# A change to a kernel

A Trainium2 kernel in raw Bass. Each change is traced through the code before it is run; then its result is given, and at the end why.

## The inputs

From the reference program:

~~~python
kernel_name = 'mk_seq_preln_d2_jaxref_r8_6f1332'
~~~

The reference program's inputs, by name, type and shape:

~~~text
L0_attn_x: float32 [16, 256, 128]
L0_attn_w_qkv: float32 [384, 128]
L0_attn_w_o: float32 [128, 128]
L0_ffn_wf: float32 [128, 128]
L0_ffn_uf: float32 [128, 128]
L0_ffn_bf: float32 [128]
L0_ffn_wi: float32 [128, 128]
L0_ffn_ui: float32 [128, 128]
L0_ffn_bi: float32 [128]
L0_ffn_wc: float32 [128, 128]
L0_ffn_uc: float32 [128, 128]
L0_ffn_bc: float32 [128]
L0_ffn_wo: float32 [128, 128]
L0_ffn_uo: float32 [128, 128]
L0_ffn_bo: float32 [128]
L0_ffn_in_c: float32 [128]
L1_attn_Wq: float32 [128, 128]
L1_attn_Wk: float32 [128, 128]
L1_attn_Wv: float32 [128, 128]
L1_attn_Wo: float32 [128, 128]
L1_ffn_gate_w: float32 [64, 128]
L1_ffn_gate_bias: float32 [64]
L1_ffn_We_gate: float32 [64, 128, 64]
L1_ffn_We_up: float32 [64, 128, 64]
L1_ffn_We_down: float32 [64, 64, 128]
L1_ffn_Ws_gate: float32 [128, 64]
L1_ffn_Ws_up: float32 [128, 64]
L1_ffn_Ws_down: float32 [64, 128]
~~~

## The kernel

This version passes the check below. Parts that the changes do not touch are left out, as marked.

~~~python
import concourse.bass as bass
from concourse import mybir
from concourse.alu_op_type import AluOpType as ALU
from contextlib import ExitStack
F32 = mybir.dt.float32
F32R = mybir.dt.float32r
BF16 = mybir.dt.bfloat16
F16 = mybir.dt.float16
ACT = mybir.ActivationFunctionType
AX = mybir.AxisListType
P = 128
B, S, D = 16, 256, 128
TILES = B * S // P
HEADS, HD = 16, 8
GROUPS = 4
NE, FF = 64, 64
PAIRS = NE // 2
UNITS = PAIRS + 1
STAGE_UNITS = 3
CHUNK = 512
CHUNKS = B * S // CHUNK
EPS = 1e-5
STATS = TILES + 6
BIG = 3e38
SCALE = float(D) ** -0.5
ROUTED_SCALE = 2.5
LOW = 4096.0
WF, WI, WC, WO, WV1, GW, WV0, WO0, UF, UI, UC, UO, WO1, WQ, WK = range(15)
SPLIT = 6
C_ID, C_POS, C_QLO, C_KLO, C_TRI, C_END = 0, 128, 640, 641, 642, 706
def begins(b):
    return isinstance(b, int) and b == 0
class Chain:
    def __init__(self, eng, sem):
        self.eng, self.sem, self.base, self.n = eng, sem, 0, 0
    def at(self, base):
        self.base, self.n = base, 0
    def did(self, ins):
        ins.then_inc(self.sem, 1)
        self.n += 1
    def settle(self, back=0):
        self.eng.wait_ge(self.sem, self.base + self.n - back)
def two_layers(nc, x, small, vec, gate_bias, gu, wd, cf32, cbf, cf16, out):
    ctx = ExitStack()
    with ctx:
        def sb(name, shape, dt=F32):
            return ctx.enter_context(nc.sbuf_tensor(name, shape, dt))
        def sem(name):
            return ctx.enter_context(nc.semaphore(name))
        X = sb("X", [P, TILES * D])
        YHI = sb("YHI", [P, B * S], F32R)
        YLO = sb("YLO", [P, B * S], F32R)
        GUH = sb("GUH", [P, UNITS * 256], F32R)
        GUL = sb("GUL", [P, UNITS * 256], F32R)
        WD = sb("WD", [P, UNITS * 128])
        W = sb("W", [P, 15 * 128])
        WH = sb("WH", [P, SPLIT * 128], F32R)
        WL = sb("WL", [P, SPLIT * 128], F32R)
        WQK = [[sb(f"W{m}S{part}", [P, HEADS * 32], F32R) for part in "hl"] for m in "qk"]
        VEC = sb("VEC", [P, 5])
        BIAS = sb("BIAS", [P, NE])
        CF = sb("CF", [P, C_END])
        CB = sb("CB", [P, 256], BF16)
        SEL = sb("SEL", [P, PAIRS * 128 + 128], F16)
        CWT = sb("CWT", [P, B * S], F16)
        IDR = sb("IDR", [P, P], F32R)
        ONES = sb("ONES", [P, P])
        EPST = sb("EPST", [P, TILES])
        MV = sb("MV", [P, TILES * 2])
        RS = sb("RS", [P, TILES])
        BN = sb("BN", [P, TILES * 6])
        NMR = sb("NMR", [P, TILES])
        COLS = sb("COLS", [P, 3 * B])
        BUF = sb("BUF", [P, 3072])
        ROT = sb("ROT", [P, 1024])
        VP = sb("VP", [P, 2 * 2 * HEADS * 32])
        US = sb("US", [P, S])
        OH2 = sb("OH2", [P, 2 * D])
        OHS = sb("OHS", [P, 2 * 2 * D])
        OT = sb("OT", [P, S])
        RD = sb("RD", [P, 2 * 4])
        NOTE = sb("NOTE", [P, 1])
        M2T = sb("M2T", [P, S], F32R)
        MX = sb("MX", [P, 2 * 4])
        ident = CF[:, C_ID:C_ID + 128]
        pos = CF[:, C_POS:C_POS + 512]
        ident_bf = CB[:, 0:128]
        causal = CB[:, 128:256]
        ident_h = SEL[:, PAIRS * 128:PAIRS * 128 + 128]
        def w(n):
            return W[:, n * 128:(n + 1) * 128]
        def wh(n):
            return WH[:, n * 128:(n + 1) * 128]
        def wl(n):
            return WL[:, n * 128:(n + 1) * 128]
        PA = ctx.enter_context(nc.psum_tensor("PA", [P, 512], F32))
        PS = ctx.enter_context(nc.psum_tensor("PS", [P, 1536], F32))
        PT = ctx.enter_context(nc.psum_tensor("PT", [P, 1536], F32))
        PB = ctx.enter_context(nc.psum_tensor("PB", [P, 512], F32))
# ... lines 100 to 125 left out
        t_norm, t_tr, t_hi, t_lo, v_mm, v_cp = (sem(n) for n in ("t_norm", "t_tr", "t_hi", "t_lo", "v_mm", "v_cp"))
        zeroed = sem("zeroed")
        km = [sem(f"km{g}") for g in range(GROUPS)]
        qk_mm, qk_pos, qk_hi, stack, s_mm, s_max, m_neg, m_tr, q_shift = (
            sem(n) for n in ("qk_mm", "qk_pos", "qk_hi", "stack", "s_mm", "s_max", "m_neg", "m_tr", "q_shift"))
        st_mm, prob, masked, pv_mm, u_cp, u_tr, u_rec, o_norm = (
            sem(n) for n in ("st_mm", "prob", "masked", "pv_mm", "u_cp", "u_tr", "u_rec", "o_norm"))
        o_tr, o_cp, o_mm, x3_done = (sem(n) for n in ("o_tr", "o_cp", "o_mm", "x3_done"))
# ... lines 134 to 138 left out
        KM = [YLO[:, g * 1024:(g + 1) * 1024] for g in range(GROUPS)]
        QKS = [YHI[:, g * 512:(g + 1) * 512] for g in range(GROUPS)]
        QS = [QKS[g][:, 0:256] for g in range(GROUPS)]
        Q2 = [YHI[:, 2048 + p * 256:2304 + p * 256] for p in range(2)]
        HM = [YHI[:, 2560 + p * 512:3072 + p * 512] for p in range(2)]
        TH = YHI[:, 3584:3840]
        TL = YHI[:, 3840:4096]
        MTP = PS[:, 1024:1280]
        M2 = M2T[:, :]
        QKF = [ROT[:, p * 512:(p + 1) * 512] for p in range(2)]
        PR = [BUF[:, p * 1536:(p + 1) * 1536] for p in range(2)]
        VPB = [VP[:, p * 1024:(p + 1) * 1024].rearrange("p (t h c) -> p t h c", t=2, c=32) for p in range(2)]
        YN = [ROT[:, p * 512:(p + 1) * 512] for p in range(2)]
        PAB = [PA, PB]
        OH = [OHS[:, p * 256:(p + 1) * 256] for p in range(2)]
        CST = [COLS[:, n * B:(n + 1) * B] for n in range(3)]
        XV = X[:, :].rearrange("p (t d) -> p t d", d=D)
        GATE = [PS[:, 0:512], PS[:, 512:1024]], [PS[:, 1024:1536], PT[:, 0:512]]
        SG = [VP[:, h * 640:h * 640 + 384] for h in range(2)]
        C = [VP[:, h * 640 + 384:h * 640 + 512] for h in range(2)]
        TMP = [VP[:, h * 640 + 512:h * 640 + 640] for h in range(2)]
        CU = VP[:, 1280:1536]
        CWS = US[:, :].bitcast(F16)
        PTH = PT[:, 0:256].bitcast(F16)
        SIL = [BUF[:, p * 512:(p + 1) * 512] for p in range(2)]
        PRD = [BUF[:, 1024 + p * 512:1536 + p * 512] for p in range(3)]
        ACTV = BUF[:, 2560:3072]
        EG = [PS[:, 0:512], PS[:, 512:1024]]
        EU = [PS[:, 1024:1536], PT[:, 0:512]]
        EC = [PT[:, 512:1024], PT[:, 1024:1536]]
        PY = PB[:, :]
        block = ctx.enter_context(nc.Block())
        def ncols(i, n):
            return bass.ds(i * n, n)
        def normalise_and_lo(dve, k):
            def normalise(G, p):
                for t in range(4):
                    at = 4 * G + t
                    nc.vector.tensor_scalar(YN[p][:, t * 128:(t + 1) * 128], X[:, bass.ds(at * D, D)],
                                            MV[:, bass.ds(at * 2, 1)], RS[:, bass.ds(at, 1)],
                                            ALU.subtract, ALU.mult).then_inc(norm[k], 1)
            def low_part(G, p):
                dve.wait_ge(hi[k], G + 1)
                nc.vector.tensor_tensor(YLO[:, ncols(G, CHUNK)], PAB[p][:, :], YHI[:, ncols(G, CHUNK)],
                                        ALU.subtract).then_inc(lo[k][p], 1)
# ... lines 184 to 192 left out
        def transpose_tiles(pe, k):
            with pe.Fori(0, CHUNKS // 2) as i:
                for p in range(2):
                    pe.wait_ge(lo[k][p], i)
                    pe.wait_ge(norm[k], 4 * (2 * i + p + 1))
                    for t in range(4):
                        ins = nc.tensor.transpose(PAB[p][:, t * 128:(t + 1) * 128], YN[p][:, t * 128:(t + 1) * 128],
                                                  ident)
                    ins.then_inc(tr[k], 1)
        def split_hi(act, k):
            with act.Fori(0, CHUNKS // 2) as i:
                for p in range(2):
                    act.wait_ge(tr[k], 2 * i + p + 1)
                    nc.scalar.activation(YHI[:, ncols(2 * i + p, CHUNK)], PAB[p][:, :], ACT.Copy).then_inc(hi[k], 1)
# ... lines 207 to 223 left out
            def spread_k(b, gr):
                n = b * GROUPS + gr
                sp.wait_ge(stack, n + 1)
                for j in range(4):
                    rows = slice(32 * j, 32 * j + 32)
                    sp.dma_start(KM[gr][rows, j * 256:(j + 1) * 256].bitcast(F32),
                                 QKS[gr][rows, 256:512].bitcast(F32)).then_inc(km[gr], 16)
# ... lines 231 to 242 left out
        def _(pool):
# ... lines 244 to 253 left out
            def rstd_all(k):
                pool.wait_ge(stats[k], STATS)
                g.tensor_scalar(RS[:, :], MV[:, 1:2 * TILES:2], EPS, None, ALU.add).then_inc(rs_add, 1)
                pool.wait_ge(rs_add, k + 1)
                g.tensor_tensor(RS[:, :], RS[:, :], EPST[:, :], ALU.pow).then_inc(rstd[k], 1)
# ... lines 259 to 269 left out
            for n in range(UNITS // STAGE_UNITS):
# ... lines 271 to 274 left out
                pool.wait_ge(gu_split, 2 * n + 1)
                g.tensor_tensor(GUL[:, cols], raw, GUH[:, cols], ALU.subtract).then_inc(gu_split, 1)
            pool.wait_ge(ro_mm, CHUNKS)
            for gr in range(GROUPS):
                g.memset(KM[gr].bitcast(F32), 0.0).then_inc(zeroed, 1)
            g.memset(M2.bitcast(F32), 0.0).then_inc(zeroed, 1)
            pool.wait_ge(ro_add, CHUNKS)
            g.memset(VP[:, :], 0.0).then_inc(zeroed, 1)
            pool.wait_ge(zeroed, 6)
            for p in range(2):
                g.memset(VPB[p][:, :, :, HD:HD + 1], 1.0).then_inc(zeroed, 1)
            rstd_all(2)
            def q_k_stack(b, gr):
                n = b * GROUPS + gr
                pool.wait_ge(qk_hi, 2 * n + 2)
                if not begins(b):
                    pool.wait_ge(q_shift, n - GROUPS + 1)
                    pool.wait_ge(km[gr], 64 * b)
                g.tensor_tensor(QKS[gr], QKF[gr % 2], HM[gr % 2], ALU.subtract).then_inc(stack, 1)
            def causal_select(b, gr):
                n = b * GROUPS + gr
                pool.wait_ge(prob, n + 1)
                first = PR[gr % 2][:, 0:1024].rearrange("p (j q) -> p j q", q=256)[:, :, 0:128]
                second = PR[gr % 2][:, 1024:1536].rearrange("p (j q) -> p j q", q=128)
                pool.wait_ge(masked, 2 * n)
                g.tensor_tensor(NOTE[:, :], ONES[:, 0:1], ONES[:, 0:1], ALU.mult)
                for part in (first, second):
                    g.affine_select(out=part, in_=part, compare_op=ALU.is_ge, fill=0.0, base=0,
                                    pattern=[[0, 4], [1, 128]], channel_multiplier=-1).then_inc(masked, 1)
            def sequence(b, last):
                for gr in range(GROUPS):
                    causal_select(b, gr)
                    if gr == 0:
                        q_k_stack(b, 3)
                    elif not last:
                        q_k_stack(b + 1, gr - 1)
            for gr in range(3):
# ... lines 312 to 319 left out
        def _(act):
            s = nc.scalar
            act.wait_ge(ld_cf, 16)
            s.activation(IDR[:, :], ident, ACT.Copy).then_inc(ident_r, 1)
            act.wait_ge(a_mm, 1)
            s.activation(CST[1], PA[:, 0:B], ACT.Copy).then_inc(a_cp, 1)
            act.wait_ge(a_mm, 2)
            s.activation(CST[2], PB[:, 0:B], ACT.Copy).then_inc(a_cp, 1)
            split_hi(act, 0)
            def scan_step(t, par):
                for h in range(2):
                    act.wait_ge(gates[h], t + 1)
                    for k, (f, bias) in enumerate(((ACT.Tanh, 2), (ACT.Sigmoid, 1), (ACT.Sigmoid, 0))):
                        col = (2, 1, 0)[k] * 128
                        s.activation(SG[h][:, col:col + 128], GATE[h][par][:, col:col + 128], f,
                                     bias=VEC[:, bias:bias + 1]).then_inc(acts[h], 1)
# ... lines 336 to 339 left out
            act.wait_ge(cu_mm, 1)
            s.activation(CU, PB[:, 0:256], ACT.Copy).then_inc(cu_cp, 1)
            with act.Fori(0, CHUNKS) as i:
                act.wait_ge(ro_add, i + 1)
                act.wait_ge(ro_tr, i)
                s.activation(ROT[:, 512:1024], ROT[:, 0:512], ACT.Tanh, bias=VEC[:, 3:4]).then_inc(ro_tanh, 1)
            def split_sequence(b):
                act.wait_ge(t_tr, b + 1)
                if not begins(b):
                    act.wait_ge(qk_mm, GROUPS * b)
                s.activation(TH, PB[:, 0:256], ACT.Copy).then_inc(t_hi, 1)
            def values(b, par):
                act.wait_ge(v_mm, b + 1)
                s.activation(VPB[par][:, :, :, 0:HD],
                             PB[:, 0:256].rearrange("p (t h d) -> p t h d", t=2, d=HD), ACT.Copy).then_inc(v_cp, 1)
            def hi_slots(b, gr):
                n = b * GROUPS + gr
                act.wait_ge(qk_pos, n + 1)
                s.activation(HM[gr % 2][:, 0:256], QKF[gr % 2][:, 0:256], ACT.Copy,
                             scale=CF[:, C_QLO:C_QLO + 1]).then_inc(qk_hi, 1)
                s.activation(HM[gr % 2][:, 256:512], QKF[gr % 2][:, 256:512], ACT.Copy,
                             scale=CF[:, C_KLO:C_KLO + 1]).then_inc(qk_hi, 1)
            def u_copy(b, gr):
                n = b * GROUPS + gr
                act.wait_ge(pv_mm, n + 1)
                s.activation(US[:, :], PB[:, 0:256], ACT.Copy).then_inc(u_cp, 1)
            def o_copy(b):
                act.wait_ge(o_tr, b + 1)
                s.activation(OT[:, :], PB[:, 0:256], ACT.Copy).then_inc(o_cp, 1)
            def exps(b, gr):
                n = b * GROUPS + gr
                act.wait_ge(st_mm, n + 1)
                if not begins(b) or gr >= 2:
                    act.wait_ge(pv_mm, n - 1)
                s.activation(PR[gr % 2], PT[:, :], ACT.Exp, scale=SCALE).then_inc(prob, 1)
            def sequence(b, par, first, last):
                for gr in range(GROUPS):
                    if gr >= 2:
                        u_copy(b, gr - 2)
                    elif not first:
                        u_copy(b - 1, gr + 2)
                    if gr == 2 and not first:
                        o_copy(b - 1)
                    exps(b, gr)
                    if gr == 0:
                        hi_slots(b, 3)
                        if not last:
                            split_sequence(b + 1)
                    elif not last:
                        if gr == 1:
                            values(b + 1, 1 - par)
                        hi_slots(b + 1, gr - 1)
# ... lines 392 to 405 left out
            with act.Fori(0, CHUNKS) as c:
                act.wait_ge(g_mm, c + 1)
                act.wait_ge(g_tr, c)
                s.activation(ROT[:, 512:1024], PA[:, :], ACT.Exp, scale=-1.0).then_inc(g_exp, 1)
                act.wait_ge(g_cwtr, c + 1)
                s.activation(CWT[:, ncols(c, CHUNK)], PTH[:, 0:CHUNK], ACT.Copy).then_inc(g_cwt, 1)
            with act.Fori(0, CHUNKS) as c:
                for u in range(UNITS):
# ... lines 414 to 423 left out
        def _(pe):
            mm = nc.tensor.matmul
            def three(out_, wn_h, wn_l, y_h, y_l, start, stop=False, skip=True):
                mm(out_, wn_h, y_h, start=start, stop=False, skip_group_check=skip)
                mm(out_, wn_h, y_l, start=False, stop=False, skip_group_check=skip)
                return mm(out_, wn_l, y_h, start=False, stop=stop, skip_group_check=skip)
# ... lines 430 to 448 left out
            def inputs_part(t, h, par):
                bank = GATE[h][par]
                cols = bass.ds(t * S + h * 128, 128)
                for k, n in enumerate((WF, WI, WC)):
                    three(bank[:, k * 128:(k + 1) * 128], wh(n), wl(n), YHI[:, cols], YLO[:, cols], start=(k == 0))
            def cell_part(t, h, par):
                pe.wait_ge(cell[h], 3 * t)
                bank = GATE[h][par]
                for k, n in ((2, UC), (1, UI), (0, UF)):
                    ins = mm(bank[:, k * 128:(k + 1) * 128], w(n), C[h], start=False, stop=True, skip_group_check=True)
                ins.then_inc(gates[h], 1)
            def scan_step(t, par, more=True):
                for h in range(2):
                    cell_part(t, h, par)
                    if more:
                        inputs_part(t + 1, h, 1 - par)
# ... lines 465 to 480 left out
            with pe.Fori(0, CHUNKS) as i:
                pe.wait_ge(ro_add, i)
                cols = ncols(i, CHUNK)
                three(PA[:, :], wh(WO), wl(WO), YHI[:, cols], YLO[:, cols], start=True, stop=True).then_inc(ro_mm, 1)
                pe.wait_ge(ro_tanh, i + 1)
                pe.wait_ge(ro_x, i)
# ... lines 487 to 489 left out
            def transpose_sequence(b):
                pe.wait_ge(t_norm, 2 * b + 2)
                for t in range(2):
                    ins = nc.tensor.transpose(PB[:, t * 128:(t + 1) * 128], OH2[:, t * 128:(t + 1) * 128], ident)
                ins.then_inc(t_tr, 1)
            def values(b):
                pe.wait_ge(t_hi, b + 1)
                pe.wait_ge(t_lo, b + 1)
                for t in range(2):
                    rows = slice(t * 128, (t + 1) * 128)
                    dst = PB[:, rows]
                    mm(dst, TH[:, rows], wh(WV1), start=True, stop=False)
                    mm(dst, TH[:, rows], wl(WV1), start=False, stop=False)
                    ins = mm(dst, TL[:, rows], wh(WV1), start=False, stop=True)
                ins.then_inc(v_mm, 1)
            def q_k(b, gr):
                n = b * GROUPS + gr
                if not begins(b) or gr > 0:
                    pe.wait_ge(qk_pos, n)
                cols = slice(gr * 128, (gr + 1) * 128)
                for m in range(2):
                    ins = three(PA[:, m * 256:(m + 1) * 256], WQK[m][0][:, cols], WQK[m][1][:, cols], TH, TL,
                                start=True, stop=True, skip=False)
                ins.then_inc(qk_mm, 1)
            def scores(b, gr):
                n = b * GROUPS + gr
                pe.wait_ge(km[gr], 64 * (b + 1))
                if not begins(b) or gr > 0:
                    pe.wait_ge(s_max, 3 * n)
                keys = KM[gr].rearrange("p (j k) -> p j k", k=256)
                dst = PS[:, 0:512].rearrange("p (j k) -> p j k", k=128)
                mm(dst, QS[gr][:, 0:128], keys[:, :, 0:128], start=True, stop=True, skip_group_check=True)
                mm(dst, ident_bf, causal.unsqueeze(1).broadcast_to([P, 4, 128]), start=False, stop=True,
                   skip_group_check=True).then_inc(s_mm, 1)
                for j in (0, 2):
                    if j == 2 and (not begins(b) or gr > 0):
                        pe.wait_ge(q_shift, n)
                    dst = PS[:, 512 + j * 256:1024 + j * 256]
                    mm(dst, QS[gr][:, 128:256], KM[gr][:, j * 256:(j + 2) * 256], start=True, stop=True,
                       skip_group_check=True)
                    mm(dst.rearrange("p (j k) -> p j k", k=256)[:, :, 128:256], ident_bf,
                       causal.unsqueeze(1).broadcast_to([P, 2, 128]), start=False, stop=True,
                       skip_group_check=True).then_inc(s_mm, 1)
            def shift_rows(b, gr):
                n = b * GROUPS + gr
                pe.wait_ge(m_neg, n + 1)
                for t in range(2):
                    cols = slice(t * 128, (t + 1) * 128)
                    ins = mm(MTP[:, cols], M2[:, cols], IDR[:, :], start=True, stop=True)
                ins.then_inc(m_tr, 1)
            def scores_t(b, gr):
                n = b * GROUPS + gr
                pe.wait_ge(q_shift, n + 1)
                if not begins(b) or gr > 0:
                    pe.wait_ge(prob, n)
                q = Q2[gr % 2]
                for j in range(4):
                    mm(PT[:, j * 256:(j + 1) * 256], KM[gr][:, j * 256:j * 256 + 128], q, start=True, stop=True)
                for j in range(4):
                    ins = mm(PT[:, 1024 + j * 128:1152 + j * 128], KM[gr][:, j * 256 + 128:j * 256 + 256],
                             q[:, 128:256], start=True, stop=True)
                ins.then_inc(st_mm, 1)
            def probs_values(b, gr, par):
                n = b * GROUPS + gr
                pe.wait_ge(masked, 2 * n + 2)
                pe.wait_ge(v_cp, b + 1)
                for j in range(4):
                    h = GROUPS * gr + j
                    dst = PB[32 * j:32 * j + 32, 0:256]
                    mm(dst, VPB[par][:, 0, h, :], PR[gr % 2][:, j * 256:(j + 1) * 256], start=True, stop=True,
                       tile_position=(0, 32 * j), skip_group_check=True)
                for j in range(4):
                    h = GROUPS * gr + j
                    ins = mm(PB[32 * j:32 * j + 32, 128:256], VPB[par][:, 1, h, :],
                             PR[gr % 2][:, 1024 + j * 128:1152 + j * 128], start=False, stop=True,
                             tile_position=(0, 32 * j), skip_group_check=True)
                ins.then_inc(pv_mm, 1)
            def transpose_u(b, gr):
                n = b * GROUPS + gr
                pe.wait_ge(u_cp, n + 1)
                for t in range(2):
                    cols = slice(t * 128, (t + 1) * 128)
                    ins = nc.tensor.transpose(PB[:, cols], US[:, cols], ident)
                ins.then_inc(u_tr, 1)
            def transpose_o(b, par):
                pe.wait_ge(o_norm, GROUPS * b + 4)
                for t in range(2):
                    cols = slice(t * 128, (t + 1) * 128)
                    ins = nc.tensor.transpose(PB[:, cols], OH[par][:, cols], ident)
                ins.then_inc(o_tr, 1)
            def project_o(b):
                pe.wait_ge(o_cp, b + 1)
                for t in range(2):
                    cols = slice(t * 128, (t + 1) * 128)
                    ins = mm(PB[:, cols], OT[:, cols], w(WO1), start=True, stop=True)
                ins.then_inc(o_mm, 1)
            def sequence(b, par, first, last):
                for gr in range(GROUPS):
                    n = b * GROUPS + gr
                    shift_rows(b, gr)
                    older = (b, gr - 2, par) if gr >= 2 else (b - 1, gr + 2, 1 - par)
                    if gr >= 2 or not first:
                        if gr == 0:
                            pe.wait_ge(o_norm, n - 2)
                            if not (isinstance(b, int) and b <= 1):
                                pe.wait_ge(x3_done, b - 1)
                        elif gr == 1:
                            pe.wait_ge(o_norm, n - 2)
                            pe.wait_ge(t_hi, b + 1 if last else b + 2)
                            pe.wait_ge(t_lo, b + 1 if last else b + 2)
                        elif gr == 2:
                            if not first:
                                pe.wait_ge(o_norm, n - 2)
                            pe.wait_ge(v_cp, b + 1 if last else b + 2)
                        else:
                            pe.wait_ge(o_norm, n - 2)
                            if not first:
                                pe.wait_ge(o_cp, b)
                        probs_values(*older)
                    if gr < 3:
                        scores(b, gr + 1)
                    elif not last:
                        scores(b + 1, 0)
                    if gr >= 2 or not first:
                        transpose_u(older[0], older[1])
                    scores_t(b, gr)
                    if gr == 0:
                        q_k(b, 3)
                        if not last:
                            if first:
                                pe.wait_ge(v_cp, 1)
                            else:
                                pe.wait_ge(o_norm, n - 1)
                            transpose_sequence(b + 1)
                    elif gr == 1:
                        if not last:
                            if not first:
                                pe.wait_ge(o_norm, n - 1)
                            values(b + 1)
                            q_k(b + 1, 0)
                    elif gr == 2:
                        if not first:
                            pe.wait_ge(o_norm, n - 1)
                            transpose_o(b - 1, 1 - par)
                        if not last:
                            q_k(b + 1, 1)
                    else:
                        if not first:
                            pe.wait_ge(o_norm, n - 1)
                            project_o(b - 1)
                        if not last:
                            q_k(b + 1, 2)
# ... lines 642 to 648 left out
            scores(0, 0)
# ... lines 650 to 654 left out
            pe.wait_ge(x3_done, 15)
            probs_values(15, 2, 1)
            transpose_u(15, 2)
            pe.wait_ge(o_norm, 4 * 15 + 3)
            probs_values(15, 3, 1)
            transpose_u(15, 3)
            transpose_o(15, 1)
# ... lines 662 to 666 left out
            with pe.Fori(0, CHUNKS) as c:
                cols = ncols(c, CHUNK)
                pe.wait_ge(g_exp, c)
                three(PA[:, :], wh(GW), wl(GW), YHI[:, cols], YLO[:, cols], start=True, stop=True).then_inc(g_mm, 1)
                pe.wait_ge(g_exp, c + 1)
                pe.wait_ge(g_use, c)
# ... lines 673 to 680 left out
            def down(c, u):
                n = c * UNITS + u
                pe.wait_ge(e_prod, n + 1)
                mm(PY, WD[:, u * 128:(u + 1) * 128], PRD[u % 3], start=(u == 0), stop=(u == UNITS - 1)
                   ).then_inc(e_down, 1)
# ... lines 686 to 720 left out
        def _(dve):
# ... lines 722 to 759 left out
            def scan_step(t):
                for h in range(2):
                    f, i, gg = (SG[h][:, k * 128:(k + 1) * 128] for k in range(3))
                    dve.wait_ge(acts[h], 3 * t + 2)
                    v.tensor_tensor(TMP[h], i, gg, ALU.mult).then_inc(cell[h], 1)
                    dve.wait_ge(acts[h], 3 * t + 3)
                    dve.wait_ge(c_init, 2)
                    v.tensor_tensor(C[h], f, C[h], ALU.mult).then_inc(cell[h], 1)
                    dve.wait_ge(cell[h], 3 * t + 2)
                    v.tensor_tensor(C[h], C[h], TMP[h], ALU.add).then_inc(cell[h], 1)
                    dve.wait_ge(cell[h], 3 * t + 3)
            with dve.Fori(0, B) as t:
                scan_step(t)
            dve.wait_ge(cu_cp, 1)
            with dve.Fori(0, CHUNKS) as i:
                dve.wait_ge(ro_mm, i + 1)
                dve.wait_ge(ro_tanh, i)
                v.tensor_tensor(ROT[:, 0:512].rearrange("p (b s) -> p b s", b=2),
                                PA[:, :].rearrange("p (b s) -> p b s", b=2),
                                CU.unsqueeze(1).broadcast_to([P, 2, S]), ALU.add).then_inc(ro_add, 1)
                dve.wait_ge(ro_tr, i + 1)
                v.tensor_tensor(X[:, ncols(i, CHUNK)], X[:, ncols(i, CHUNK)], PS[:, 0:512], ALU.add).then_inc(ro_x, 1)
            dve.wait_ge(ro_x, CHUNKS)
            row_stats(2)
            dve.wait_ge(rstd[2], 1)
            def norm_sequence(b):
                if not begins(b):
                    dve.wait_ge(t_tr, b)
                for t in range(2):
                    at = 2 * b + t
                    v.tensor_scalar(OH2[:, t * 128:(t + 1) * 128], X[:, bass.ds(at * D, D)], MV[:, bass.ds(at * 2, 1)],
                                    RS[:, bass.ds(at, 1)], ALU.subtract, ALU.mult).then_inc(t_norm, 1)
            def lo_sequence(b):
                dve.wait_ge(t_hi, b + 1)
                v.tensor_tensor(TL, PB[:, 0:256], TH, ALU.subtract).then_inc(t_lo, 1)
            def positions(b, gr):
                n = b * GROUPS + gr
                dve.wait_ge(qk_mm, n + 1)
                if not begins(b) or gr >= 2:
                    dve.wait_ge(stack, n - 1)
                v.tensor_tensor(QKF[gr % 2], PA[:, :], pos, ALU.add).then_inc(qk_pos, 1)
            def shift_q(b, gr):
                n = b * GROUPS + gr
                dve.wait_ge(m_tr, n + 1)
                if not begins(b) or gr >= 2:
                    dve.wait_ge(st_mm, n - 1)
                v.tensor_tensor(Q2[gr % 2], QS[gr], MTP, ALU.add).then_inc(q_shift, 1)
            def maxima(b, gr, bank):
                n = b * GROUPS + gr
                dve.wait_ge(s_mm, 3 * n + bank + 1)
                if bank == 0 and (not begins(b) or gr > 0):
                    dve.wait_ge(m_neg, n)
                col, k = ((0, 128), (4, 256), (6, 256))[bank]
                v.tensor_reduce(MX[:, col:col + 512 // k], PS[:, bank * 512:(bank + 1) * 512].rearrange(
                    "p (j k) -> p j k", k=k), AX.X, ALU.max).then_inc(s_max, 1)
            def negate_maxima(b, gr):
                n = b * GROUPS + gr
                dve.wait_ge(s_max, 3 * n + 3)
                if not begins(b) or gr > 0:
                    dve.wait_ge(m_tr, n)
                v.tensor_scalar(M2[:, 0:256:32], MX[:, :], -1.0, None, ALU.mult).then_inc(m_neg, 1)
            def normalise_o(b, gr, par):
                n = b * GROUPS + gr
                dve.wait_ge(u_tr, n + 1)
                if not begins(b) or gr > 0:
                    dve.wait_ge(o_norm, n)
                if not begins(b) and gr == 0:
                    dve.wait_ge(o_tr, b - 1)
                u = PB[:, 0:256].rearrange("p (t j c) -> p t j c", t=2, c=32)
                rd = RD[:, :].rearrange("p (t j) -> p t j", t=2)
                v.reciprocal(rd, u[:, :, :, HD]).then_inc(u_rec, 1)
                dve.wait_ge(u_rec, n + 1)
                o = OH[par].rearrange("p (t g j c) -> p t g j c", t=2, g=4, c=HD)[:, :, gr, :, :]
                v.tensor_tensor(o, u[:, :, :, 0:HD], rd.unsqueeze(3).broadcast_to([P, 2, 4, HD]), ALU.mult
                                ).then_inc(o_norm, 1)
            def add_o(b):
                dve.wait_ge(o_mm, b + 1)
                v.tensor_tensor(X[:, ncols(b, 256)], X[:, ncols(b, 256)], PB[:, 0:256], ALU.add).then_inc(x3_done, 1)
            def sequence(b, par, first, last):
                for gr in range(GROUPS):
                    shift_q(b, gr)
                    if gr == 0 and not last:
                        norm_sequence(b + 1)
                    ahead = (b, gr + 1) if gr < 3 else (b + 1, 0)
                    if gr < 3 or not last:
                        maxima(*ahead, 0)
                        maxima(*ahead, 1)
                    if gr >= 2:
                        normalise_o(b, gr - 2, par)
                    elif not first:
                        normalise_o(b - 1, gr + 2, 1 - par)
                    if gr < 3 or not last:
                        maxima(*ahead, 2)
                        negate_maxima(*ahead)
                    if gr == 0:
                        positions(b, 3)
                        if not last:
                            lo_sequence(b + 1)
                    elif not last:
                        positions(b + 1, gr - 1)
                    if gr == 3 and not first:
                        add_o(b - 1)
# ... lines 862 to 877 left out
            add_o(15)
            dve.wait_ge(x3_done, B)
            row_stats(3)
            dve.wait_ge(rstd[3], 1)
            normalise_and_lo(dve, 1)
            G4 = 4 * 8
            def buf(k, shape=None):
                return VP[:, k * 256:(k + 1) * 256]
# ... lines 886 to 890 left out
            PER = 38
# ... lines 892 to 894 left out
                def op(ins):
                    ch.did(ins)
                    ch.settle()
# ... lines 898 to 981 left out
def kernel(**inputs):
# ... lines 983 to 1031 left out
    for name, arr in (("x", a["L0_attn_x"]), ("small", small), ("vec", vec), ("gate_bias", a["L1_ffn_gate_bias"]),
# ... lines 1033 to 1035 left out
        args.append(nc.dram_tensor(name, arr.shape, mybir.dt.from_np(arr.dtype), kind="ExternalInput").ap())
    args.append(nc.dram_tensor("out", (B, S, D), F32, kind="ExternalOutput").ap())
# ... lines 1038 to 1041 left out
~~~

## The check

Each version is built for the chip and then run in the instruction-level simulator with its race detector on. The run must end, and the outputs must be finite and agree with the reference within bounds. A version can fail by a data race, a semaphore race, a deadlock, NaN or inf, wrong values, a read of memory that it has not written, or a refusal by the build. The simulator fills memory that was never written with NaN and refuses most reads of bytes that still belong to an earlier tile.

## Change 1, to the kernel above

~~~diff
--- before.py
+++ after.py
@@ -149,6 +149,7 @@
         PR = [BUF[:, p * 1536:(p + 1) * 1536] for p in range(2)]
         VPB = [VP[:, p * 1024:(p + 1) * 1024].rearrange("p (t h c) -> p t h c", t=2, c=32) for p in range(2)]
         YN = [ROT[:, p * 512:(p + 1) * 512] for p in range(2)]
+        PBU, PBS = PB[:, 0:256], PB[:, 256:512]
         PAB = [PA, PB]
         OH = [OHS[:, p * 256:(p + 1) * 256] for p in range(2)]
         CST = [COLS[:, n * B:(n + 1) * B] for n in range(3)]
@@ -303,11 +304,11 @@
                                     pattern=[[0, 4], [1, 128]], channel_multiplier=-1).then_inc(masked, 1)
             def sequence(b, last):
                 for gr in range(GROUPS):
-                    causal_select(b, gr)
                     if gr == 0:
                         q_k_stack(b, 3)
                     elif not last:
                         q_k_stack(b + 1, gr - 1)
+                    causal_select(b, gr)
             for gr in range(3):
                 q_k_stack(0, gr)
             sequence(0, False)
@@ -347,11 +348,11 @@
                 act.wait_ge(t_tr, b + 1)
                 if not begins(b):
                     act.wait_ge(qk_mm, GROUPS * b)
-                s.activation(TH, PB[:, 0:256], ACT.Copy).then_inc(t_hi, 1)
+                s.activation(TH, PBS, ACT.Copy).then_inc(t_hi, 1)
             def values(b, par):
                 act.wait_ge(v_mm, b + 1)
                 s.activation(VPB[par][:, :, :, 0:HD],
-                             PB[:, 0:256].rearrange("p (t h d) -> p t h d", t=2, d=HD), ACT.Copy).then_inc(v_cp, 1)
+                             PBS.rearrange("p (t h d) -> p t h d", t=2, d=HD), ACT.Copy).then_inc(v_cp, 1)
             def hi_slots(b, gr):
                 n = b * GROUPS + gr
                 act.wait_ge(qk_pos, n + 1)
@@ -362,10 +363,10 @@
             def u_copy(b, gr):
                 n = b * GROUPS + gr
                 act.wait_ge(pv_mm, n + 1)
-                s.activation(US[:, :], PB[:, 0:256], ACT.Copy).then_inc(u_cp, 1)
+                s.activation(US[:, :], PBU, ACT.Copy).then_inc(u_cp, 1)
             def o_copy(b):
                 act.wait_ge(o_tr, b + 1)
-                s.activation(OT[:, :], PB[:, 0:256], ACT.Copy).then_inc(o_cp, 1)
+                s.activation(OT[:, :], PBS, ACT.Copy).then_inc(o_cp, 1)
             def exps(b, gr):
                 n = b * GROUPS + gr
                 act.wait_ge(st_mm, n + 1)
@@ -374,21 +375,21 @@
                 s.activation(PR[gr % 2], PT[:, :], ACT.Exp, scale=SCALE).then_inc(prob, 1)
             def sequence(b, par, first, last):
                 for gr in range(GROUPS):
+                    if gr == 0:
+                        hi_slots(b, 3)
+                    elif not last:
+                        hi_slots(b + 1, gr - 1)
                     if gr >= 2:
                         u_copy(b, gr - 2)
                     elif not first:
                         u_copy(b - 1, gr + 2)
+                    if gr == 0 and not last:
+                        split_sequence(b + 1)
+                    if gr == 1 and not last:
+                        values(b + 1, 1 - par)
+                    exps(b, gr)
                     if gr == 2 and not first:
                         o_copy(b - 1)
-                    exps(b, gr)
-                    if gr == 0:
-                        hi_slots(b, 3)
-                        if not last:
-                            split_sequence(b + 1)
-                    elif not last:
-                        if gr == 1:
-                            values(b + 1, 1 - par)
-                        hi_slots(b + 1, gr - 1)
             act.wait_ge(zeroed, 8)
             split_sequence(0)
             values(0, 0)
@@ -489,21 +490,28 @@
                 ins.then_inc(ro_tr, 1)
             def transpose_sequence(b):
                 pe.wait_ge(t_norm, 2 * b + 2)
+                if not begins(b):
+                    if not (isinstance(b, int) and b <= 2):
+                        pe.wait_ge(x3_done, b - 2)
+                    pe.wait_ge(v_cp, b)
                 for t in range(2):
-                    ins = nc.tensor.transpose(PB[:, t * 128:(t + 1) * 128], OH2[:, t * 128:(t + 1) * 128], ident)
+                    ins = nc.tensor.transpose(PBS[:, t * 128:(t + 1) * 128], OH2[:, t * 128:(t + 1) * 128], ident)
                 ins.then_inc(t_tr, 1)
             def values(b):
                 pe.wait_ge(t_hi, b + 1)
                 pe.wait_ge(t_lo, b + 1)
                 for t in range(2):
                     rows = slice(t * 128, (t + 1) * 128)
-                    dst = PB[:, rows]
-                    mm(dst, TH[:, rows], wh(WV1), start=True, stop=False)
-                    mm(dst, TH[:, rows], wl(WV1), start=False, stop=False)
-                    ins = mm(dst, TL[:, rows], wh(WV1), start=False, stop=True)
+                    dst = PBS[:, rows]
+                    mm(dst, TH[:, rows], wh(WV1), start=True, stop=False, skip_group_check=True)
+                    mm(dst, TH[:, rows], wl(WV1), start=False, stop=False, skip_group_check=True)
+                    ins = mm(dst, TL[:, rows], wh(WV1), start=False, stop=True, skip_group_check=True)
                 ins.then_inc(v_mm, 1)
             def q_k(b, gr):
                 n = b * GROUPS + gr
+                if gr == 0:
+                    pe.wait_ge(t_hi, b + 1)
+                    pe.wait_ge(t_lo, b + 1)
                 if not begins(b) or gr > 0:
                     pe.wait_ge(qk_pos, n)
                 cols = slice(gr * 128, (gr + 1) * 128)
@@ -511,25 +519,29 @@
                     ins = three(PA[:, m * 256:(m + 1) * 256], WQK[m][0][:, cols], WQK[m][1][:, cols], TH, TL,
                                 start=True, stop=True, skip=False)
                 ins.then_inc(qk_mm, 1)
-            def scores(b, gr):
+            def scores_first(b, gr):
                 n = b * GROUPS + gr
                 pe.wait_ge(km[gr], 64 * (b + 1))
                 if not begins(b) or gr > 0:
-                    pe.wait_ge(s_max, 3 * n)
+                    pe.wait_ge(s_max, 3 * n - 2)
                 keys = KM[gr].rearrange("p (j k) -> p j k", k=256)
                 dst = PS[:, 0:512].rearrange("p (j k) -> p j k", k=128)
                 mm(dst, QS[gr][:, 0:128], keys[:, :, 0:128], start=True, stop=True, skip_group_check=True)
                 mm(dst, ident_bf, causal.unsqueeze(1).broadcast_to([P, 4, 128]), start=False, stop=True,
                    skip_group_check=True).then_inc(s_mm, 1)
-                for j in (0, 2):
-                    if j == 2 and (not begins(b) or gr > 0):
+            def scores_second(b, gr, j):
+                n = b * GROUPS + gr
+                if not begins(b) or gr > 0:
+                    if j == 0:
+                        pe.wait_ge(s_max, 3 * n - 1)
+                    else:
                         pe.wait_ge(q_shift, n)
-                    dst = PS[:, 512 + j * 256:1024 + j * 256]
-                    mm(dst, QS[gr][:, 128:256], KM[gr][:, j * 256:(j + 2) * 256], start=True, stop=True,
-                       skip_group_check=True)
-                    mm(dst.rearrange("p (j k) -> p j k", k=256)[:, :, 128:256], ident_bf,
-                       causal.unsqueeze(1).broadcast_to([P, 2, 128]), start=False, stop=True,
-                       skip_group_check=True).then_inc(s_mm, 1)
+                dst = PS[:, 512 + j * 256:1024 + j * 256]
+                mm(dst, QS[gr][:, 128:256], KM[gr][:, j * 256:(j + 2) * 256], start=True, stop=True,
+                   skip_group_check=True)
+                mm(dst.rearrange("p (j k) -> p j k", k=256)[:, :, 128:256], ident_bf,
+                   causal.unsqueeze(1).broadcast_to([P, 2, 128]), start=False, stop=True,
+                   skip_group_check=True).then_inc(s_mm, 1)
             def shift_rows(b, gr):
                 n = b * GROUPS + gr
                 pe.wait_ge(m_neg, n + 1)
@@ -551,8 +563,9 @@
                 ins.then_inc(st_mm, 1)
             def probs_values(b, gr, par):
                 n = b * GROUPS + gr
+                if not begins(b) or gr > 0:
+                    pe.wait_ge(o_norm, n)
                 pe.wait_ge(masked, 2 * n + 2)
-                pe.wait_ge(v_cp, b + 1)
                 for j in range(4):
                     h = GROUPS * gr + j
                     dst = PB[32 * j:32 * j + 32, 0:256]
@@ -569,76 +582,50 @@
                 pe.wait_ge(u_cp, n + 1)
                 for t in range(2):
                     cols = slice(t * 128, (t + 1) * 128)
-                    ins = nc.tensor.transpose(PB[:, cols], US[:, cols], ident)
+                    ins = nc.tensor.transpose(PBU[:, cols], US[:, cols], ident)
                 ins.then_inc(u_tr, 1)
-            def transpose_o(b, par):
+            def transpose_o(b, par, newest):
                 pe.wait_ge(o_norm, GROUPS * b + 4)
+                pe.wait_ge(v_cp, newest + 1)
                 for t in range(2):
                     cols = slice(t * 128, (t + 1) * 128)
-                    ins = nc.tensor.transpose(PB[:, cols], OH[par][:, cols], ident)
+                    ins = nc.tensor.transpose(PBS[:, cols], OH[par][:, cols], ident)
                 ins.then_inc(o_tr, 1)
             def project_o(b):
                 pe.wait_ge(o_cp, b + 1)
                 for t in range(2):
                     cols = slice(t * 128, (t + 1) * 128)
-                    ins = mm(PB[:, cols], OT[:, cols], w(WO1), start=True, stop=True)
+                    ins = mm(PBS[:, cols], OT[:, cols], w(WO1), start=True, stop=True, skip_group_check=True)
                 ins.then_inc(o_mm, 1)
             def sequence(b, par, first, last):
                 for gr in range(GROUPS):
-                    n = b * GROUPS + gr
+                    ahead = (b, gr + 1) if gr < 3 else (b + 1, 0)
+                    if gr < 3 or not last:
+                        scores_first(*ahead)
+                        scores_second(*ahead, 0)
                     shift_rows(b, gr)
+                    if gr == 0:
+                        q_k(b, 3)
+                    elif not last:
+                        q_k(b + 1, gr - 1)
                     older = (b, gr - 2, par) if gr >= 2 else (b - 1, gr + 2, 1 - par)
                     if gr >= 2 or not first:
-                        if gr == 0:
-                            pe.wait_ge(o_norm, n - 2)
-                            if not (isinstance(b, int) and b <= 1):
-                                pe.wait_ge(x3_done, b - 1)
-                        elif gr == 1:
-                            pe.wait_ge(o_norm, n - 2)
-                            pe.wait_ge(t_hi, b + 1 if last else b + 2)
-                            pe.wait_ge(t_lo, b + 1 if last else b + 2)
-                        elif gr == 2:
-                            if not first:
-                                pe.wait_ge(o_norm, n - 2)
-                            pe.wait_ge(v_cp, b + 1 if last else b + 2)
-                        else:
-                            pe.wait_ge(o_norm, n - 2)
-                            if not first:
-                                pe.wait_ge(o_cp, b)
+                        if gr == 2:
+                            pe.wait_ge(v_cp, b + 1)
                         probs_values(*older)
-                    if gr < 3:
-                        scores(b, gr + 1)
-                    elif not last:
-                        scores(b + 1, 0)
+                    if gr == 0 and not last:
+                        transpose_sequence(b + 1)
+                    if gr == 1 and not last:
+                        values(b + 1)
+                    if gr == 3 and not first:
+                        project_o(b - 1)
+                    if gr < 3 or not last:
+                        scores_second(*ahead, 2)
                     if gr >= 2 or not first:
                         transpose_u(older[0], older[1])
+                    if gr == 2 and not first:
+                        transpose_o(b - 1, 1 - par, b if last else b + 1)
                     scores_t(b, gr)
-                    if gr == 0:
-                        q_k(b, 3)
-                        if not last:
-                            if first:
-                                pe.wait_ge(v_cp, 1)
-                            else:
-                                pe.wait_ge(o_norm, n - 1)
-                            transpose_sequence(b + 1)
-                    elif gr == 1:
-                        if not last:
-                            if not first:
-                                pe.wait_ge(o_norm, n - 1)
-                            values(b + 1)
-                            q_k(b + 1, 0)
-                    elif gr == 2:
-                        if not first:
-                            pe.wait_ge(o_norm, n - 1)
-                            transpose_o(b - 1, 1 - par)
-                        if not last:
-                            q_k(b + 1, 1)
-                    else:
-                        if not first:
-                            pe.wait_ge(o_norm, n - 1)
-                            project_o(b - 1)
-                        if not last:
-                            q_k(b + 1, 2)
             pe.wait_ge(ld_cb, 16)
             pe.wait_ge(zeroed, 8)
             pe.wait_ge(qk_split, 12)
@@ -646,19 +633,19 @@
             values(0)
             for gr in range(3):
                 q_k(0, gr)
-            scores(0, 0)
+            scores_first(0, 0)
+            scores_second(0, 0, 0)
+            scores_second(0, 0, 2)
             sequence(0, 0, True, False)
             with pe.Fori(0, 7) as k:
                 sequence(2 * k + 1, 1, False, False)
                 sequence(2 * k + 2, 0, False, False)
             sequence(15, 1, False, True)
+            for gr in (2, 3):
+                probs_values(15, gr, 1)
+                transpose_u(15, gr)
             pe.wait_ge(x3_done, 15)
-            probs_values(15, 2, 1)
-            transpose_u(15, 2)
-            pe.wait_ge(o_norm, 4 * 15 + 3)
-            probs_values(15, 3, 1)
-            transpose_u(15, 3)
-            transpose_o(15, 1)
+            transpose_o(15, 1, 15)
             project_o(15)
             transpose_tiles(pe, 1)
             pe.wait_ge(ld_sel, 16)
@@ -791,7 +778,7 @@
                                     RS[:, bass.ds(at, 1)], ALU.subtract, ALU.mult).then_inc(t_norm, 1)
             def lo_sequence(b):
                 dve.wait_ge(t_hi, b + 1)
-                v.tensor_tensor(TL, PB[:, 0:256], TH, ALU.subtract).then_inc(t_lo, 1)
+                v.tensor_tensor(TL, PBS, TH, ALU.subtract).then_inc(t_lo, 1)
             def positions(b, gr):
                 n = b * GROUPS + gr
                 dve.wait_ge(qk_mm, n + 1)
@@ -825,7 +812,7 @@
                     dve.wait_ge(o_norm, n)
                 if not begins(b) and gr == 0:
                     dve.wait_ge(o_tr, b - 1)
-                u = PB[:, 0:256].rearrange("p (t j c) -> p t j c", t=2, c=32)
+                u = PBU.rearrange("p (t j c) -> p t j c", t=2, c=32)
                 rd = RD[:, :].rearrange("p (t j) -> p t j", t=2)
                 v.reciprocal(rd, u[:, :, :, HD]).then_inc(u_rec, 1)
                 dve.wait_ge(u_rec, n + 1)
@@ -834,29 +821,30 @@
                                 ).then_inc(o_norm, 1)
             def add_o(b):
                 dve.wait_ge(o_mm, b + 1)
-                v.tensor_tensor(X[:, ncols(b, 256)], X[:, ncols(b, 256)], PB[:, 0:256], ALU.add).then_inc(x3_done, 1)
+                v.tensor_tensor(X[:, ncols(b, 256)], X[:, ncols(b, 256)], PBS, ALU.add).then_inc(x3_done, 1)
             def sequence(b, par, first, last):
                 for gr in range(GROUPS):
+                    ahead = (b, gr + 1) if gr < 3 else (b + 1, 0)
+                    more = gr < 3 or not last
+                    if more:
+                        maxima(*ahead, 0)
                     shift_q(b, gr)
+                    if gr == 0:
+                        positions(b, 3)
+                    elif not last:
+                        positions(b + 1, gr - 1)
                     if gr == 0 and not last:
                         norm_sequence(b + 1)
-                    ahead = (b, gr + 1) if gr < 3 else (b + 1, 0)
-                    if gr < 3 or not last:
-                        maxima(*ahead, 0)
+                    if more:
                         maxima(*ahead, 1)
+                        maxima(*ahead, 2)
+                        negate_maxima(*ahead)
+                    if gr == 0 and not last:
+                        lo_sequence(b + 1)
                     if gr >= 2:
                         normalise_o(b, gr - 2, par)
                     elif not first:
                         normalise_o(b - 1, gr + 2, 1 - par)
-                    if gr < 3 or not last:
-                        maxima(*ahead, 2)
-                        negate_maxima(*ahead)
-                    if gr == 0:
-                        positions(b, 3)
-                        if not last:
-                            lo_sequence(b + 1)
-                    elif not last:
-                        positions(b + 1, gr - 1)
                     if gr == 3 and not first:
                         add_o(b - 1)
             dve.wait_ge(zeroed, 8)
~~~

### Trace

1. The diff in order.
 - New names `PBU = PB[:, 0:256]` and `PBS = PB[:, 256:512]`. PB is `[P, 512]` F32, 2 KiB per partition, so both are halves of one PSUM bank.
 - Pool `sequence`: `q_k_stack` moves before `causal_select`.
 - ACT: `split_sequence`, `values` and `o_copy` read PBS, while `u_copy` reads PBU. The order becomes `hi_slots`, `u_copy`, split or values, `exps`, `o_copy`.
 - PE `transpose_sequence`, `values`, `transpose_o` and `project_o` write PBS. New waits appear on x3_done, v_cp, t_hi and t_lo.
 - PE `scores` is split into `scores_first` and `scores_second`, with finer s_max waits on the PS banks.
 - PE `probs_values` gains the o_norm wait and loses v_cp; `transpose_u` writes PBU; `sequence` and the tail are reordered.
 - DVE `lo_sequence` and `add_o` read PBS and `normalise_o` reads PBU; `sequence` is reordered.

2. Operands. The new names are views of an F32 PSUM tensor, used by PE, ACT and DVE only. PE writes fp32 into PSUM, and `lo_sequence` and `add_o` keep one PSUM input each. PBS first holds data from `transpose_sequence(0)`, which runs before `split_sequence(0)` gets past `t_tr >= 1`. These are legal and written before being read.

3. Accumulation bits. Does a start in PBS break a group in PBU? The Trainium skill's PSUM page says a first matmul clears the bits of the whole bank over the written quadrants. In `probs_values`, four `start=True` matmuls into 32-row quadrants are followed directly by four `start=False` matmuls on the same queue, with no PBS matmul between them. In `values` each 128-column group is three consecutive matmuls, and the second group starts only after the first has finished. No open group is cut, so values survive.

4. Split scores. For n=1, `scores_first` waits `s_max >= 1` (bank 0 maximum of n=0) and `scores_second` with j=0 waits `s_max >= 2` (bank 1). With j=2 it waits `q_shift >= 1`, which follows the reading of MTP in PS bank 2, and m_neg and m_tr before that cover bank 2's maximum. For n=37 the thresholds are 109, 110 and 37; for n=63 they are 187, 188 and 63. Each names the reader of the bank about to be overwritten. Each PS bank stays ordered.

5. Deadlock, middle trip b=5, gr=0 (n=20).
 - PE issues `scores_first(5,1)` (`s_max >= 61`, already reached), then `scores_second` j=0 and `shift_rows` (`m_neg >= 21`). Next is `q_k(5,3)` (`qk_pos >= 23`, given by `positions(5,2)` in the previous sequence).
 - `probs_values(4,2)` waits `o_norm >= 18`, given by `normalise_o(4,1)` at the end of sequence 4, gr=3.
 - `transpose_sequence(6)` waits `t_norm >= 14`. DVE reaches that after `maxima(5,1,0)`, `shift_q(5,0)` and `positions(5,3)`, all fed by PE instructions already issued. It also waits `x3_done >= 4` and `v_cp >= 6`, both from earlier work.
 - `scores_second` j=2 waits `q_shift >= 21`, and then DVE finishes maxima and negation. ACT runs `hi_slots(5,3)`, `u_copy(4,2)` and `split_sequence(6)`. DVE's `lo_sequence` gets t_hi, and `normalise_o(4,2)` gets u_tr.
 - The first trip skips the older group. The last trip skips the ahead work, and its tail uses `o_norm >= 62`, then 63. No cycle appears in the printed lines.

6. Same bytes in PBS. `transpose_sequence(6)` waits `x3_done >= 4`, so `add_o(3)` is done, and `v_cp >= 6`, so the values copy of sequence 5 is done. `values(6)` waits t_hi and t_lo, `transpose_o` waits the newest v_cp, and `project_o` waits o_cp. At b=15 `transpose_sequence` does not run, so no x3_done wait precedes `transpose_o(14)`. It does wait `o_norm >= 60`, which DVE raises in sequence 15, after `add_o(13)` on its strict FIFO queue. The byte ranges hold up.

7. Same bytes in PBU and SBUF. `probs_values` number n waits `o_norm >= n`, so the previous `normalise_o` has read PBU. `transpose_u` waits u_cp. US is rewritten only after the next pv_mm, which is behind that o_norm. The removed v_cp wait is replaced at gr==2 by `v_cp >= b + 1`, ahead of the first use of VPB for b, and queue order covers gr=3 and the later groups. TH is rewritten after `qk_mm >= 4(b+1)`, and TL after t_hi. These reorderings are covered.

8. Whole bank of PB. Previously every user of PB touched columns 0 to 255, so the waits that protected the bytes also separated engines on the bank. Is that still so with two halves? Take b=1, gr=0.
 - PE: `probs_values(0,2)` ends with `ins.then_inc(pv_mm, 1)`, making pv_mm 3. The next PE work is `transpose_sequence(2)`, with waits `t_norm >= 6` and `v_cp >= 2`; x3_done is skipped because b=2. It then writes PBS.
 - ACT: `u_copy(0,2)` waits `pv_mm >= 3` and reads PBU on all 128 partitions, raising u_cp to 3.
 - Nothing in `transpose_sequence` waits u_cp. t_norm comes from DVE's `norm_sequence(2)`, placed before `normalise_o(0,2)`, and depends on `t_tr >= 2` and `positions(1,3)`, not on `u_copy(0,2)`. v_cp reaches 2 in sequence 0.
 - So a PE write and an ACT read are unordered in the same bank and the same four quadrants, at different columns.

9. The same pattern recurs. At gr=1 `values(b+1)` follows `probs_values` with waits on t_hi and t_lo only, while `u_copy` may be reading PBU. At gr=0 `transpose_u` waits u_cp and may write PBU while `split_sequence` (ACT) or `lo_sequence` (DVE) reads PBS. At gr=3 `project_o` writes PBS beside `u_copy`. In the loop the case repeats for each b: at b=5 `transpose_sequence(6)` meets `u_copy(4,2)`.

10. Does disjoint columns excuse it? The Trainium skill's PSUM page says two engines on one bank × quadrant collide whether they touch the same bytes or disjoint columns, that the hardware does not arbitrate, and that guarding is by bank × quadrant, not by address. The check counts a PSUM bank conflict as a data race. The partial exclusions (u_cp before `transpose_u`, o_norm before `probs_values`) do not cover step 8's pair.

11. Left-out lines include the DVE tail, `normalise_and_lo` in part, `row_stats`, and the rest of `kernel`. They cannot add a wait to the printed body of `transpose_sequence`.

12. Weighing. Byte-level ordering, accumulation bits, liveness and score thresholds are all covered. The fault is the PB bank shared between PBU and PBS with no wait between the halves. Its first printed occurrence is around `probs_values(0,0)` in sequence 0, gr=2, or at the latest step 8's pair: at gr=3, `probs_values(0,1)` has no PBS write after it because `first` skips `project_o`, so b=1 is the clear case. It is unordered on every schedule. The forecast is a data race through a PSUM bank conflict; the remaining doubt is whether disjoint columns in one bank are reported.

Verdict before the run: it fails with a data race (chance of passing: 27 in 100).

### Result

The version failed with a data race.

~~~text
PsumBankConflict: PSUM bank conflict (core 0): PE WRITE(PB) and the earlier Activation READ(PB) both use PSUM bank 7, partitions 0-31, and nothing orders them: the earlier instruction is Activation instruction #131 and engine PE is only synchronized with Activation instructions through #128.
Prior Instruction I-599 : ACT Activation wait:S[v_mm]>=2 out=[dt.float32@VP_set+1024:[[2048, 128], [32, 32], [1, 8]]] in=[dt.float32@PB_set+256:[[512, 128], [1, 256]], 0, 1, 0] func=ActivationFunctionType.Copy  update:S[v_cp]++1
Current Instruction I-1486 :  PE Matmult wait:S[masked]>=2 out=[dt.float32@PB_set:[[512, 32], [1, 256]]] in=[dt.float32@BUF_set:[[3072, 128], [1, 256]], dt.float32@VP_set:[[2048, 128], [1, 32]]] start_tensor_calc=True stop_tensor_calc=True tile_size=(128, 32) tile_position=(0, 0) 
~~~

## Trying a fix

The message pairs Activation's `values(1, 1)` read of `PBS` (`v_mm` >= 2, offset 256) with PE's first matmul of `probs_values(0, 0)` (`masked` >= 2, `PBU`), both in PSUM bank 7, partitions 0-31. PE is synchronized with Activation only through #128, and the read is #131. In sequence 0, gr=2, the changed wait `pe.wait_ge(v_cp, b + 1)` is met by the first values copy; the old code asked for `b + 2`. Steps 8 and 9 name sister pairs between the halves. PA, PS, PT and PB fill all eight banks, so this repair orders the bank's users: `u_cp` before `transpose_sequence`, `values` and `project_o`; `t_lo` or `v_cp` before `transpose_u`; `o_norm` before `transpose_o`; `v_cp`, `o_cp` or `x3_done` before `probs_values`, in the tail too. The PE `sequence` is where every writer is issued.

~~~diff
--- before.py
+++ after.py
@@ -611,7 +611,13 @@
                     older = (b, gr - 2, par) if gr >= 2 else (b - 1, gr + 2, 1 - par)
                     if gr >= 2 or not first:
-                        if gr == 2:
-                            pe.wait_ge(v_cp, b + 1)
+                        if gr == 0:
+                            pe.wait_ge(x3_done, b - 1)
+                        elif gr == 2:
+                            pe.wait_ge(v_cp, b + 1 if last else b + 2)
+                        elif gr == 3 and not first:
+                            pe.wait_ge(o_cp, b)
                         probs_values(*older)
+                        if gr != 2:
+                            pe.wait_ge(u_cp, b * GROUPS + gr - 1)
                     if gr == 0 and not last:
                         transpose_sequence(b + 1)
@@ -623,6 +629,11 @@
                         scores_second(*ahead, 2)
                     if gr >= 2 or not first:
+                        if gr == 0 and not last:
+                            pe.wait_ge(t_lo, b + 2)
+                        elif gr == 1 and not last:
+                            pe.wait_ge(v_cp, b + 2)
                         transpose_u(older[0], older[1])
                     if gr == 2 and not first:
+                        pe.wait_ge(o_norm, b * GROUPS + 1)
                         transpose_o(b - 1, 1 - par, b if last else b + 1)
                     scores_t(b, gr)
@@ -642,8 +653,8 @@
                 sequence(2 * k + 2, 0, False, False)
             sequence(15, 1, False, True)
+            pe.wait_ge(x3_done, 15)
             for gr in (2, 3):
                 probs_values(15, gr, 1)
                 transpose_u(15, gr)
-            pe.wait_ge(x3_done, 15)
             transpose_o(15, 1, 15)
             project_o(15)
~~~

Every PE write to PB now follows the last Activation or DVE read of either half, and the two readers stay apart because a PE write stands between them or `t_hi` orders them. The new risk is a deadlock: at b=5 the waits are `x3_done` >= 4, `u_cp` >= 19, `t_lo` >= 7, `v_cp` >= 7, `o_norm` >= 21 and `o_cp` >= 5, each supplied by work that PE has already fed. Left-out Activation and DVE tails are a smaller doubt. Chance of passing: 86 in 100.

The patched version passed the check.

The run confirms that the added waits order PB's two halves; the patched version was not run on a chip. This cures the fault and keeps the split, but gives up overlap between the halves. On the last trip the `u_cp` waits at gr=0 and 1 precede no `PBS` write, so they are early. No run tested the hunks separately. "The PE `sequence` is where every writer is issued" is false: `transpose_sequence(0)`, `values(0)` and the tail lie outside it.

## Why change 1 failed

By the Trainium skill's PSUM page, two engines on one bank × quadrant must be ordered, even at disjoint columns. Before the change, `pe.wait_ge(v_cp, b + 1 if last else b + 2)` ordered the values copy ahead of `probs_values`.

A chip could be harmed: by that page an overlap raises `PSUM_COLLISION`, with mostly wrong read data. Whether these two overlap in time is not run.

The trace in hindsight. The forecast was right. Steps 8 and 10 decided it, by the bank rule, but with a later pair than the reported one.

Step 12: "b=1 is the clear case". Sequence 0, gr=2, is already clear. Step 12 named that place without showing a pair; step 7 tested the replaced `v_cp` wait for VPB bytes only.

Step 8: "x3_done is skipped because b=2". That call comes from `sequence(2 * k + 1, ...)` inside `Fori`, so `b` is no int and the wait is issued with value 0, met at once.

Step 8: "every user of PB touched columns 0 to 255". `PY = PB[:, :]` and `PAB[1]` use 512. For the same reason step 2's "PBS first holds data from `transpose_sequence(0)`" is wrong: `split_hi(act, 0)` reads all 512 columns of `PAB[1]` earlier on ACT's queue.

The pair of `transpose_sequence(2)` and `u_copy(0, 2)` is real by the code, not run alone; the patched version orders it by `u_cp` >= 3.

To carry over. When a change places two streams in different columns of one PSUM bank and loosens waits, check every cross-engine pair by bank and quadrant. For each wait that is removed or whose threshold drops, such as `b + 2` to `b + 1`, name the reader it no longer covers.
